# A change to a kernel

A Trainium2 kernel in raw Bass. Each change is traced through the code before it is run; then its result is given, and at the end why.

## The inputs

The reference program's inputs, by name, type and shape:

~~~text
x: float32 [4, 1024, 512]
cond_1024: float32 [4, 512]
L0_cond_ln_g: float32 [512]
L0_cond_ln_b: float32 [512]
L0_cond_Wg: float32 [512, 512]
L0_cond_bg: float32 [512]
L0_cond_Wb: float32 [512, 512]
L0_cond_bb: float32 [512]
L0_cond_Wqkv: float32 [1536, 512]
L0_cond_bqkv: float32 [1536]
L0_cond_Wp: float32 [512, 512]
L0_cond_bp: float32 [512]
L0_cond_W1: float32 [2048, 512]
L0_cond_b1: float32 [2048]
L0_cond_W2: float32 [512, 2048]
L0_cond_b2: float32 [512]
~~~

## The kernel

This version passes the check below. Parts that the changes do not touch are left out, as marked.

~~~python
from contextlib import ExitStack
import concourse.bass as bass
from concourse import mybir
ALU = mybir.AluOpType
ACT = mybir.ActivationFunctionType
AX = mybir.AxisListType
F32 = mybir.dt.float32
FR = mybir.dt.float32r
F16 = mybir.dt.float16
BF16 = mybir.dt.bfloat16
EPS = 1e-05
SPLIT = [(0, 0), (0, 1), (1, 0)]
PROJECTED = {(0, "start"): [(0, 0, 0, 6)], (0, "end"): [(1, 0, 0, 6)],
             (2, "end"): [(2, 0, 0, 6)], (3, "mid"): [(2, 1, 0, 3)], (3, "end"): [(2, 1, 3, 6)]}
for _fill in range(3, 9):
    PROJECTED[4 * _fill - 7, "end"] = [(_fill, 0, 0, 4)]
    PROJECTED[4 * _fill - 6, "mid"] = [(_fill, 0, 4, 6)]
    PROJECTED[4 * _fill - 6, "end"] = [(_fill, 1, 0, 2)]
    PROJECTED[4 * _fill - 5, "mid"] = [(_fill, 1, 2, 4)]
    PROJECTED[4 * _fill - 5, "end"] = [(_fill, 1, 4, 6)]
PROJECTED[29, "end"] = [(9, 0, 0, 6)]
PROJECTED[30, "mid"] = [(9, 1, 0, 3)]
PROJECTED[30, "end"] = [(9, 1, 3, 6)]
EVACUATED = {0: 0, 1: 1, 2: 4, 3: 8, 4: 12, 5: 16, 6: 20, 7: 24, 8: 28, 9: 31}
PROJECTED_SHORT = {}
# ... lines 26 to 31 left out
EVACUATED_SHORT = {8: 27, 9: 31}
LN_STEP = {5: 0, 7: 1}
OUT_STATS_STEP = {29: 0}
OUT_STATS_LATE = 2
OUT_STATS_SHORT = {28: 0, 31: 1}
PAIR_ADD_STEP = {1: 2, 2: 3, 5: 0, 6: 1}
OUT_SCALE_STEP = {31: 0}
OUT_FINISH_LATE = {3: 0, 11: 1}
OUT_SCALE_LATE = {7: 1}
RESIDUAL_STEP = {12: 0, 24: 1}
NORM_SCALE_STEP = {15: 0, 20: 1}
NORM_GAIN_STEP = {16: 0, 28: 1}
OUT_NORM_STEP = {19: 0, 24: 1}
OUT_LOW_STEP = {23: 0, 27: 1}
OUT_HIGH_STEP = {22: 0, 25: 1}
LATE_SHORT = {1: 0, 3: 1}
RESIDUAL_SHORT = {15: 0, 16: 1}
OUT_NORM_SHORT = {18: 0, 19: 1}
OUT_LOW_SHORT = {21: 0, 23: 1}
OUT_SCALE_SHORT = {29: 0}
OUT_FINISH_SHORT = {31: 0}
OUT_HIGH_SHORT = {19: 0, 21: 1}
V_STORE_STEP = {22: 0, 26: 1}
RECIP_STEP = 9
RECIP_STORE_STEP = 10
RESIDUAL_LOAD_STEP = 1
OUT_LOAD_STEP = 14
def conditioned_attention(nc, x, cond, ln_g, ln_b, Wg, bg, Wb, bb, Wqkv, bqkv, Wp, bp, out):
    B, N, D = x.shape
    HD = 32
    H = D // HD
    DC = D // 128
    NV = B * H
    NT = B * N // 128
    ITERS = NV // 4
    PAIRS = NT // 2
    LEAD = N // 256 + 1
    QW = N // 4
    ROOT = float(D) ** 0.5
    SLOTS = 8
    LAST_TILES = PAIRS - LEAD
    FIRST_OUTS = H // 4
    END = ITERS - FIRST_OUTS
    x_rows = x.rearrange("b n d -> (b n) d")
    out_rows = out.rearrange("b n d -> (b n) d")
    qk_d = nc.dram_tensor("qk_scratch", [4, B, D, N], F32, kind="Internal").ap()
    v_d = nc.dram_tensor("v_scratch", [NV, 128, N // 128, HD], F32, kind="Internal").ap()
    att_d = nc.dram_tensor("att_scratch", [B, D, N], F32, kind="Internal").ap()
    rcp_d = nc.dram_tensor("rcp_scratch", [B, H, N], F32, kind="Internal").ap()
    gb_d = nc.dram_tensor("gain_bias_scratch", [PAIRS, 2, D], F32, kind="Internal").ap()
    mark_d = nc.dram_tensor("mark_scratch", [2, 1, 16], F32, kind="Internal").ap()
# ... lines 83 to 89 left out
    with ExitStack() as ctx:
        def sb(name, shape, dt=F32):
            return ctx.enter_context(nc.sbuf_tensor(name, shape, dt))
        def sem(name):
            return ctx.enter_context(nc.semaphore(name))
        ps_st = ctx.enter_context(nc.psum_tensor("ps_st", [128, 3, 512], F32))
        ps_a = ctx.enter_context(nc.psum_tensor("ps_a", [128, 2, 512], F32))
        ps_o = ctx.enter_context(nc.psum_tensor("ps_o", [128, 512], F32))
        ps_s = ctx.enter_context(nc.psum_tensor("ps_s", [128, 512], F32))
        ps_w = ctx.enter_context(nc.psum_tensor("ps_w", [128, 512], F32))
# ... lines 100 to 118 left out
        o_stage = sb("o_stage", [128, 2, 512])
# ... lines 120 to 174 left out
        pv_done = sem("pv_done")
        pair_added = sem("pair_added")
        sum_done = sem("sum_done")
        o_taken = sem("o_taken")
        s_taken = sem("s_taken")
        rcp_done = sem("rcp_done")
        rcp_out = sem("rcp_out")
        att_out = [sem(f"att_out{s}") for s in range(2)]
# ... lines 183 to 227 left out
        LAST = ITERS - 1
        LATE = END - 1
        PRE_LOAD_STEP = {11 + 2 * t: t for t in range(8)}
        PRE_NORM_STEP = {13 + 2 * t: t for t in range(8)}
        PRE_HIGH_STEP = {14 + 2 * t: t for t in range(8)}
        PRE_LOW_STEP = {15 + 2 * t: t for t in range(8)}
        PRE_MM_STEP = {16 + 2 * t: t for t in range(8)}
        PRE_ADD_STEP = {17 + 2 * t: t for t in range(8)}
        ACC_LOAD_STEP = {2: 0, 3: 1, 5: 2, 6: 3, 12: 4, 15: 5, 16: 6, 18: 7}
        ACC_ADD_STEP = {9: 0, 10: 1, 11: 2, 13: 3, 22: 4, 24: 5, 25: 6, 27: 7}
        LATE_MM_STEP = {8: 0, 10: 1}
        LATE_SUM_STEP = {9: 0, 11: 1}
        LATE_HIGH_STEP = {4: 0, 5: 1}
        ATT_LAST = 128 * ((NV - 4) // 2) + 64
        FIN_ORDER = [0, 2, 4, 6, 1, 3, 5, 7]
        ACT_TILES = (2, 5)
        FIN_LAST = [((ACT_TILES.index(n) + 1 if n in ACT_TILES else n + 1 - sum(m < n for m in ACT_TILES)),
                     2 * sum(m < n for m in ACT_TILES)) for n in range(8)]
        ONE = 1
        start_at_one = [*qk_out, *v_out, rcp_out, out_summed, out_pool]
        PAIR_BEFORE = 8
        OUT_BEFORE = 2
        def need(eng, semaphore, value):
            if not isinstance(value, int) or value > 0:
                eng.wait_ge(semaphore, value)
# ... lines 253 to 257 left out
        NG = 2 * DC
# ... lines 259 to 262 left out
        ST_BANK = [0, 1, 2] * 5 + [1]
        ST_AFTER = [r - 3 for r in range(15)] + [13]
        ST_AFTER[0:3] = [12 - 16, 15 - 16, 14 - 16]
        A_LEAD = 16 + 8 + 1
        def lead_item(k):
            return ([(0, q) for q in range(16)] + [(1, q) for q in range(4)] + [(0, 16)]
                    + [(1, q) for q in range(4, 8)])[k]
        LEAD_STAGE = dict(enumerate((f, part) for f in range(2, 8) for part in range(2)))
        LEAD_STEPS = 15
        LEAD_SPAN = {s + 2: (2 * s, 2 * s + 2) for s in range(9)} | {
            11: (18, 20), 12: (20, 21), 13: (21, 23), 14: (23, 25)}
        def ring_items(k):
            if k < 4:
                return [(2 * k, 1, 8 + 2 * k), (2 * k + 1, 1, 9 + 2 * k)]
            items = {4: [(8, 2, 0), (9, 2, 1), (10, 1, 16)], 5: [(11, 2, 2), (12, 2, 3)],
                     6: [(13, 2, 4), (14, 2, 5)], 7: [(15, 2, 6), (16, 2, 7)]}
            return items[k]
        def ring_uses(i, s, k, last):
            uses = []
            for pos, ahead, item in ring_items(k):
                if last and s + ahead > 3:
                    continue
                gone = 2 if last and s == 2 and item == 16 else 0
                uses.append((i + (s + ahead) // 4, (s + ahead) % 4, item,
                             A_LEAD + 17 * (4 * i + s) + pos - gone, (A_LEAD + 17 * s + pos) % 2))
            return uses
        def evacuated(stages, step):
            stage = stages.get(step - 1)
            return stage[0] if stage and (stage[1] == 1 or stage[0] < 2) else None
        TAKEN_AT = {step: fill for fill, step in EVACUATED.items()}
        TAKEN_SHORT = {step: fill for fill, step in EVACUATED_SHORT.items()}
        SUM_SLOT = [2, 3, 6, 7]
        W_BANK = [ps_st[:, 0, :], ps_st[:, 1, :], ps_st[:, 2, :], ps_s[:]]
        LEAD_BANK = W_BANK + [ps_st[:, 0, :], ps_st[:, 1, :], ps_w[:], ps_o[:]]
        LEAD_BEFORE = [4 - 8, 5 - 8, 2 - 8, 3 - 8, 0, 1, 6 - 8, 7 - 8]
        def bank_of(fill, lead):
            return LEAD_BANK[fill] if lead else ps_w[:]
        def qk_slot(fill, part, lead):
            if lead and fill > 3:
                return p32[:, fill - 2, part * 512:(part + 1) * 512].bitcast(FR)
            return qkT_s[:, fill % 2, part, :]
        FIN_BANK = [ps_st[:, 0, :], ps_st[:, 1, :], ps_st[:, 2, :], ps_a[:, 0, :], ps_a[:, 1, :], ps_w[:], ps_s[:], ps_o[:]]
        RING_ALL = max(use[3] for s in range(4) for k in range(8) for use in ring_uses(LAST, s, k, True)) + 1
        block = ctx.enter_context(nc.Block())
        @block.sync
        def _(sp):
            def load_gain(dst, dst_sem, pair):
                src = gb_d[bass.ds(pair, 1), :, :].rearrange("a c d -> a (c d)")
                sp.dma_start(dst[:].rearrange("p c d -> p (c d)"),
                             src.to_broadcast([128, 2 * D])).then_inc(dst_sem, 16)
# ... lines 313 to 336 left out
            def at_tile(tiles, T):
                per = N // 128
                part = tiles[bass.ds(T // per, 1), bass.ds(T % per, 1)]
                return part.rearrange("b t p c n -> (b t p) c n")
            def load_x(pair, a):
                sp.dma_start(x_tile[:, a, :], x_rows[bass.ds((2 * pair + a) * 128, 128), :]).then_inc(x_in[a], 16)
            def store_rows(pair, fill, lead=False):
                w, half = (fill - 2) // 2, fill % 2
                per = N // 256
                sp.wait_ge(tile_ev, 8 * pair + fill + 1 + PAIR_BEFORE)
                for part in range(2):
                    dst = qk_pairs[2 * w + part, bass.ds(pair // per, 1), bass.ds(pair % per, 1), :, 2 * half:2 * half + 2, :]
                    sp.dma_start(dst.rearrange("b t p c n -> (b t p) c n"),
                                 qk_slot(fill, part, lead).bitcast(F32).rearrange("p (c n) -> p c n", n=256)
                                 ).then_inc(qk_out[half], 16)
            def store_v(pair, a):
                sp.wait_ge(tile_ev, 8 * pair + 7 + a + PAIR_BEFORE)
                sp.dma_start(at_tile(v_tiles, 2 * pair + a), v_parts[:, a]).then_inc(v_out[a], 16)
            def wait_pairs(pairs):
                for s in range(2):
                    sp.wait_ge(qk_out[s], 64 * pairs + ONE)
                    sp.wait_ge(v_out[s], 16 * pairs + ONE)
            def load_stacks(v, s):
                for row, part in ((0, 0), (1, 0), (2, 1)):
                    sp.dma_start(q_stack[row * HD:(row + 1) * HD, s, :].bitcast(F32),
                                 qk_heads[part, bass.ds(v, 1)].rearrange("a d n -> (a d) n")).then_inc(qk_in[s], 16)
                for row, part in ((0, 2), (1, 3), (2, 2)):
                    sp.dma_start(k_stack[row * HD:(row + 1) * HD, s, :].bitcast(F32),
                                 qk_heads[part, bass.ds(v, 1)].rearrange("a d n -> (a d) n")).then_inc(qk_in[s], 16)
            def load_v(v, s):
                sp.dma_start(v_head[:, s, :, :], v_d[bass.ds(v, 1)].rearrange("a p t c -> (a p) t c")
                             ).then_inc(v_in[s], 16)
            def store_row(v, s):
                sp.wait_ge(max_chain, 3 * v + 3)
                for part in range(2):
                    sp.dma_start(q_stack[96 + part:97 + part, s, :].bitcast(F32),
                                 max_rows[:, s % 2, part, :].bitcast(F32)).then_inc(row_in[s % 2], 16)
            def store_att(v, s):
                slot = s % 2
                sp.wait_ge(o_taken, v + 1)
                for e in range(4):
                    sp.dma_start(att_heads[bass.ds(v, 1), e].rearrange("v d n -> (v d) n"),
                                 o_stage[HD * e:HD * e + HD, slot, 0:QW]).then_inc(att_out[slot], 16)
            def store_sums(v, s):
                slot = s % 2
                sp.wait_ge(s_taken, v + 1)
                for e in range(4):
                    sp.dma_start(sum_t[HD * e:HD * e + HD, s, :], o_stage[HD * e:HD * e + 1, slot, QW:2 * QW]
                                 ).then_inc(att_out[slot], 16)
            def store_recips(i):
                sp.wait_ge(rcp_done, i + 1)
                sp.dma_start(rcp_heads[bass.ds(i, 1)].rearrange("a p s j -> (a p) s j"), rcp_t[:]).then_inc(rcp_out, 16)
            def load_att(pair, a):
                sp.wait_ge(out_lo, 2 * (pair - 1) + a + 1 + OUT_BEFORE)
                sp.dma_start(att_t[:, a], at_tile(att_tiles, 2 * pair + a)).then_inc(att_in[a], 16)
            def load_scale(pair, a):
                sp.wait_ge(out_normed, 2 * (pair - 1) + a + 1 + OUT_BEFORE)
                per = N // 128
                T = 2 * pair + a
                part = rcp_tiles[bass.ds(T // per, 1), bass.ds(T % per, 1)]
                for s in range(4):
                    sp.dma_start(scale_t[32 * s:32 * s + 32, a],
                                 part[:, :, s].rearrange("b t c n -> (b t) c n").to_broadcast([32, DC, 128])
                                 ).then_inc(scale_in[a], 16)
            def load_residual(pair, a):
                sp.wait_ge(out_summed, 2 * pair + ONE)
                sp.dma_start(res_t[:, a, :], x_rows[bass.ds((2 * pair + a) * 128, 128), :]).then_inc(res_in[a], 16)
            def load_acc(t):
                if t == 0:
                    sp.wait_ge(tile_mm, 8 * PAIRS)
                T = 2 * END + t
                sp.dma_start(acc[t], x_rows[T * 128:(T + 1) * 128, :]).then_inc(acc_in[t // 4], 16)
            def load_pre(t):
# ... lines 410 to 419 left out
                T = 2 * END + t
# ... lines 421 to 425 left out
            def store_fin(v, s):
                slot = s % 2
                sp.wait_ge(end_normed, s + 1)
                for e in range(4):
                    sp.dma_start(fin_t[HD * s:HD * s + HD, e * QW:(e + 1) * QW], o_stage[HD * e:HD * e + HD, slot, 0:QW]
                                 ).then_inc(att_out[slot], 16)
            sp.wait_ge(ln_pool, 8)
            load_gain(gq_s, gq_in, 1)
# ... lines 434 to 464 left out
            for a in range(2):
                store_v(LEAD - 1, a)
            def iteration(i, tiles, norms, outs, first=False, last=False, gather=False):
                pair = i - FIRST_OUTS
                for s in range(4):
                    u = 4 * i + s
                    for k in range(8):
                        step = 8 * s + k
                        if step == 0:
# ... lines 474 to 478 left out
                            wait_pairs(i + LEAD if tiles else PAIRS)
                        if k == 1 and not (last and s > 0):
                            need(sp, st_ready, 16 * u)
                            load_stacks(u + 3, (s + 3) % 4)
                        if k == 4 and not (first and s == 0) and not (last and s > 0):
                            store_att(u - 1, (s + 3) % 4)
                        if k == 4 and not (last and s > 0):
                            need(sp, pv_done, 4 * u)
                            load_v(u + 3, (s + 3) % 4)
                        if k == 5 and not (last and s == 3):
                            store_row(u + 1, (s + 1) % 4)
                        if k == 7 and last and s > 0:
                            store_fin(u - 1, (s + 3) % 4)
                        elif k == 7 and not (first and s == 0):
                            store_sums(u - 1, (s + 3) % 4)
                        if outs and step == RESIDUAL_LOAD_STEP:
                            for a in range(2):
                                load_residual(pair, a)
                        if step == RECIP_STORE_STEP and not first:
                            store_recips(i - 1)
                        if last and step == 0:
# ... lines 500 to 507 left out
                        if last and step in PRE_LOAD_STEP:
                            load_pre(PRE_LOAD_STEP[step])
                        if outs and step == OUT_LOAD_STEP and not last:
                            sp.wait_ge(out_pool, 10 * pair + ONE)
                            load_gain(go_s, go_in, pair)
# ... lines 513 to 516 left out
                        if tiles:
# ... lines 518 to 520 left out
                            if step in V_STORE_STEP:
                                store_v(i + LEAD, V_STORE_STEP[step])
            iteration(0, True, True, False, first=True)
            with sp.Fori(1, FIRST_OUTS) as i:
                iteration(i, True, True, False)
# ... lines 526 to 537 left out
            for n, t in enumerate(FIN_ORDER):
                sp.wait_ge(fin_ready, n + 1)
                T = 2 * END + t
# ... lines 541 to 545 left out
        def _(pe):
            f_ident = ident[:]
            def split_product(dst, left, right, count=range(12)):
                for n in count:
                    c, (lp, rp) = n // 3, SPLIT[n % 3]
                    mm = pe.matmul(dst, left[:, lp, c, :], right[:, rp, c, :], start=(n == 0), stop=(n == 11))
                return mm
# ... lines 553 to 575 left out
            def stage(pair, fill, part, lead=False, lo=0, hi=6):
                bank = bank_of(fill, lead)
                if part == 0 and lo == 0:
                    before = LEAD_BEFORE[fill] if lead else fill - 1
                    pe.wait_ge(tile_ev, 8 * pair + before + 1 + PAIR_BEFORE)
                if fill < 2:
                    pe.wait_ge(ln_pool, 8 * pair + 4 * fill + 4)
# ... lines 583 to 600 left out
            def out_part(pair, a, part, lo=0, hi=6):
                P = 2 * pair + a
                if part == 0 and lo == 0:
                    pe.wait_ge(out_lo, P + 1 + OUT_BEFORE)
                    pe.wait_ge(out_summed, P + ONE)
                mm = split_product(ps_w[:], oT_s[:, a], wp_s[:], range(6 * part + lo, 6 * part + hi))
                if part == 1 and hi == 6:
                    mm.then_inc(out_projected, 1)
            def a_item(g, s, item, m, parity):
                v = 4 * g + s
                need(pe, a_used, m - 1)
                if item == 16:
                    pe.wait_ge(max_chain, 3 * v + 1)
                    pe.transpose(ps_a[0:8, parity, 0:128], neg_max[:, s % 2, :], f_ident).then_inc(a_ready, 1)
                    return
                t, half = item // 2, item % 2
                if item == 0:
                    pe.wait_ge(qk_in[s], 96 * g + 96)
                pe.matmul(ps_a[:, parity, :], q_stack[0:96, s, t * 128:(t + 1) * 128],
                          k_stack[0:96, s, half * 512:(half + 1) * 512], start=True, stop=True).then_inc(a_ready, 1)
            def turned_scores(g, s, k, e):
                if k == 0 and e == 0:
                    pe.wait_ge(row_in[s % 2], 64 * g + 32 * (s // 2) + 32)
                    if isinstance(g, int) and (g, s) == (0, 0):
                        pe.wait_ge(ones_set, 1)
                        pe.wait_ge(tile_ev, 8 * (LEAD - 1) + 6 + PAIR_BEFORE)
                need(pe, exp_done, 64 * g + 16 * s + ST_AFTER[2 * k + e] + 1)
                pe.matmul(ps_st[:, ST_BANK[2 * k + e], :], k_stack[0:98, s, k * 128:(k + 1) * 128],
                          q_stack[0:98, s, e * 512:(e + 1) * 512], start=True, stop=True).then_inc(st_ready, 1)
            def weighted(g, s, k):
                v = 4 * g + s
                if k == 0:
                    pe.wait_ge(v_in[s], 16 * g + 16)
                    if isinstance(g, int) and (g, s) == (0, 0):
                        pe.wait_ge(tile_ev, 8 * LEAD + PAIR_BEFORE)
                    need(pe, o_taken, v)
                if k % 2 == 0:
                    pe.wait_ge(exp_done, 64 * g + 16 * s + 2 * k + 4)
                for e in range(4):
                    mm = pe.matmul(ps_o[HD * e:HD * e + HD, 0:QW], v_head[:, s, k, :], p32[:, k, e * QW:(e + 1) * QW],
                                   start=(k == 0), stop=(k == 7))
                if k % 2:
                    mm.then_inc(pv_done, 1)
            def pair_sums(g, s, j):
                v = 4 * g + s
                if j == 0:
                    need(pe, s_taken, v)
                pe.wait_ge(pair_added, 16 * g + 4 * s + j + 1)
                for e in range(4):
                    mm = pe.matmul(ps_s[HD * e:HD * e + HD, 0:QW], root_s[:], p32[:, SUM_SLOT[j], e * QW:(e + 1) * QW],
                                   start=(j == 0), stop=(j == 3))
                mm.then_inc(sum_done, 1)
            def slab_sums(g, s, j):
                v = 4 * g + s
                if j == 0:
                    pe.wait_ge(s_taken, v)
                for k in (2 * j, 2 * j + 1):
                    for e in range(4):
                        mm = pe.matmul(ps_s[HD * e:HD * e + HD, 0:QW], root_s[:], p32[:, k, e * QW:(e + 1) * QW],
                                       start=(k == 0), stop=(k == 7))
                mm.then_inc(sum_done, 1)
            def fin_part(n):
                t = FIN_ORDER[n]
                pe.wait_ge(fin_lo, t % 2 + 1)
                rows = slice(t * 128, (t + 1) * 128)
                for m, (left, rp) in enumerate(((fin_high, 0), (fin_high, 1), (fin_low, 0))):
                    mm = pe.matmul(FIN_BANK[n], left[:, rows], wp_s[:, rp, DC - 1, :], start=False, stop=(m == 2))
                mm.then_inc(fin_projected, 1)
            def pre_part(t):
                pe.wait_ge(pre_low, t + 1)
                if t == 0:
                    pe.wait_ge(out_summed, 2 * END + ONE)
                else:
                    pe.wait_ge(pre_added, t)
                for n in range(9):
                    c, (lp, rp) = n // 3, SPLIT[n % 3]
                    mm = pe.matmul(ps_w[:], oT_s[:, t % 2, lp, c, :], wp_s[:, rp, c, :], start=(n == 0), stop=(n == 8))
                mm.then_inc(pre_projected, 1)
# ... lines 679 to 695 left out
            def iteration(i, tiles, outs, first=False, last=False, turning=False):
                pair = i - FIRST_OUTS
                for s in range(4):
                    for k in range(8):
                        step = 8 * s + k
                        uses = ring_uses(i, s, k, last)
                        def project(at):
                            if last:
                                if at == "end" and step in LATE_MM_STEP:
                                    for part in range(2):
                                        out_part(pair, LATE_MM_STEP[step], part)
                                if at == "end" and step in PRE_MM_STEP:
                                    pre_part(PRE_MM_STEP[step])
                                return
                            for fill, part, lo, hi in (PROJECTED if tiles else PROJECTED_SHORT).get((step, at), ()):
                                if fill < 8 and tiles:
                                    if fill == 0 and outs:
                                        pe.wait_ge(out_summed, 2 * pair + ONE)
                                    stage(i + LEAD, fill, part, lo=lo, hi=hi)
                                elif fill >= 8 and outs:
                                    if (fill, part, lo) == (8, 0, 0):
                                        pe.wait_ge(tile_ev, 8 * (i + LEAD + 1 if tiles else PAIRS) + PAIR_BEFORE)
                                    out_part(pair, fill - 8, part, lo=lo, hi=hi)
# ... lines 719 to 730 left out
                            turned_scores(*after, 1)
                        if last or tiles:
                            for use in uses[2:]:
                                a_item(*use)
                        before = (i - (s == 0), (s - 1) % 4)
                        behind = not (first and s == 0)
                        finishing = turning and s == 0
                        if k == 0 and behind and (tiles or finishing):
                            for j in (0, 1):
                                pair_sums(*before, j)
                            for j in range(4, 8):
                                weighted(*before, j)
                        if k == 4 and behind and (tiles or finishing):
                            for j in (2, 3):
                                pair_sums(*before, j)
                        if k == 4 and tiles:
                            for j in range(4):
                                weighted(i, s, j)
                        if k % 2 and not tiles:
                            for j in (k - 3, k - 2):
                                if j >= 0:
                                    weighted(i, s, j)
                                elif not finishing:
                                    weighted(*before, j + 8)
                            if turning and s == 0 and k == 7:
                                for j in (0, 1):
                                    slab_sums(i, s, j)
                            elif turning and s == 1 and k == 1:
                                for j in (2, 3):
                                    slab_sums(*before, j)
                            elif not finishing:
                                slab_sums(*(before if k == 1 else (i, s)), (k - 3) // 2 % 4)
                        project("end")
                        if not last and not tiles:
                            for use in uses[2:]:
                                a_item(*use)
                        project("last")
            iteration(0, True, False, first=True)
            with pe.Fori(1, FIRST_OUTS) as i:
                iteration(i, True, False)
            with pe.Fori(FIRST_OUTS, LAST_TILES - 1) as i:
                iteration(i, True, True)
            iteration(LAST_TILES - 1, True, True)
            iteration(LAST_TILES, False, True, turning=True)
            with pe.Fori(LAST_TILES + 1, ITERS - 1) as i:
                iteration(i, False, True)
            iteration(ITERS - 1, False, True, last=True)
            for k in range(6, 8):
                weighted(ITERS - 1, 3, k)
            slab_sums(ITERS - 1, 3, 3)
            pe.wait_ge(pre_added, 8)
            for n, t in enumerate(FIN_ORDER):
                if n == 0:
                    pe.wait_ge(exp_done, 16 * NV)
                if n == 3:
                    pe.wait_ge(a_used, RING_ALL)
# ... lines 787 to 794 left out
        def _(act):
            for c in range(len(chunks)):
                kind, w, part, _ = chunks[c]
                act.wait_ge(w_turned, c + 1)
                bank = W_BANK[c % 4].rearrange("p (c n) -> p c n", c=DC)
                if kind == "g":
# ... lines 801 to 804 left out
                if c == NG - 1:
                    act.wait_ge(cond_turned, 1)
                    nc.scalar.activation(condT[:].rearrange("p c n -> p (c n)"), ps_w[:, 0:4 * DC], ACT.Copy
                                         ).then_inc(cond_ready, 1)
            act.wait_ge(s_bias, 64)
            def tile_high(pair, fill, lead=False):
                bank = bank_of(fill, lead)
                act.wait_ge(tile_mm, 8 * pair + fill + 1)
                if fill < 2:
                    nc.scalar.activation(hT_s[:, 0, :, fill * 128:(fill + 1) * 128],
                                         bank.rearrange("p (c n) -> p c n", c=DC), ACT.Copy).then_inc(tile_hi, 1)
                    return
                w, half = (fill - 2) // 2, fill % 2
                act.wait_ge(qk_out[half], 64 * pair + (0 if lead else 32 * w) + ONE)
                for c in range(2):
                    high = nc.scalar.activation(qk_slot(fill, 0, lead)[:, c * 256:(c + 1) * 256], bank[:, c * 256:(c + 1) * 256],
                                                ACT.Identity, bias=bqk_s[:, 2 * half + c, w:w + 1])
                high.then_inc(tile_hi, 1)
            def out_high(pair, a):
                act.wait_ge(out_normed, 2 * pair + a + 1 + OUT_BEFORE)
                act.wait_ge(out_projected, 2 * (pair - 1) + a + 1 + OUT_BEFORE)
                nc.scalar.activation(oT_s[:, a, 0], att_t[:, a], ACT.Copy).then_inc(out_hi, 1)
            def take_out(v, s, end=False):
                act.wait_ge(pv_done, 4 * v + 4)
                if not (isinstance(v, int) and v < 2):
                    act.wait_ge(att_out[s % 2], ATT_LAST if end else 128 * (v // 2))
                nc.scalar.activation(o_stage[:, s % 2, 0:QW], ps_o[:, 0:QW], ACT.Copy).then_inc(o_taken, 1)
            def take_sums(v, s):
                act.wait_ge(sum_done, 4 * v + 4)
                nc.scalar.activation(o_stage[:, s % 2, QW:2 * QW], ps_s[:, 0:QW], ACT.Copy).then_inc(s_taken, 1)
            def pre_split(t):
                act.wait_ge(pre_normed, t + 1)
                if t < 2:
                    act.wait_ge(out_projected, 2 * LATE + t + 1 + OUT_BEFORE)
                else:
                    act.wait_ge(pre_projected, t - 1)
                nc.scalar.activation(oT_s[:, t % 2, 0, 0:DC - 1], att_t[:, t % 2, 0:DC - 1], ACT.Copy).then_inc(pre_high, 1)
            def exps(i, step, paired):
                n, k = 64 * i + 2 * step, step % 8
                j = 2 * (k // 4) + k % 2 if paired else k // 2
                freed = 16 * i + 4 * (step // 8) + j - 3
                for e in range(2):
                    act.wait_ge(st_ready, n + e + 1)
                    if e == 0:
                        need(act, pair_added if paired and k not in SUM_SLOT else sum_done, freed)
                    nc.scalar.activation(p32[:, k, e * 512:(e + 1) * 512], ps_st[:, ST_BANK[2 * k + e], :], ACT.Exp
                                         ).then_inc(exp_done, 1)
            for a in range(2):
                tile_high(0, a, lead=True)
            with act.Fori(0, LEAD - 1) as p:
                for fill in range(2, 6):
                    tile_high(p, fill, lead=True)
                for a in range(2):
                    tile_high(p + 1, a, lead=True)
            for fill in range(2, 6):
                tile_high(LEAD - 1, fill, lead=True)
            def iteration(i, tiles, outs, first=False, last=False, turning=False):
                pair = i - FIRST_OUTS
                for step in range(32):
                    s, k = step // 8, step % 8
                    fill = TAKEN_AT.get(step) if tiles else None
                    if first and step == 2:
                        for half in range(2):
                            act.wait_ge(qk_out[half], 64 * LEAD + ONE)
                    if fill in (0, 1):
                        tile_high(i + LEAD, fill)
                    paired = tiles or (turning and s == 0)
                    exps(i, step, paired)
                    if k == 2 and not (first and s == 0):
                        take_out(4 * i + s - 1, (s + 3) % 4, end=last and s == 3)
                    if k == (6 if paired else 2) and not (first and s == 0):
                        take_sums(4 * i + s - 1, (s + 3) % 4)
                    if fill in (2, 3, 4, 5):
                        tile_high(i + LEAD, fill)
                    highs = LATE_HIGH_STEP if last else OUT_HIGH_STEP if tiles else OUT_HIGH_SHORT
                    if outs and step in highs:
                        out_high(pair, highs[step])
                    if last and step in PRE_HIGH_STEP:
                        pre_split(PRE_HIGH_STEP[step])
            iteration(0, True, False, first=True)
            with act.Fori(1, FIRST_OUTS) as i:
                iteration(i, True, False)
            with act.Fori(FIRST_OUTS, LAST_TILES - 1) as i:
                iteration(i, True, True)
            iteration(LAST_TILES - 1, True, True)
            iteration(LAST_TILES, False, True, turning=True)
            with act.Fori(LAST_TILES + 1, ITERS - 1) as i:
                iteration(i, False, True)
            iteration(ITERS - 1, False, True, last=True)
            for half in range(2):
                act.wait_ge(fin_normed, half + 1)
                for e in range(2, 4):
                    nc.scalar.dma_start(fin_t[3 * HD:4 * HD, e * QW + half * 128:e * QW + half * 128 + 128],
                                        o_stage[HD * e:HD * e + HD, 1, half * 128:half * 128 + 128]).then_inc(fin_in[half], 16)
            for half in range(2):
                for slot in range(2):
                    act.wait_ge(att_out[slot], ATT_LAST + 64 * (1 - slot))
                act.wait_ge(fin_in[half], 64)
                parts = [rows.rearrange("p (e h n) -> p e h n", h=2, n=128)[:, :, half] for rows in (fin_high, fin_t)]
                nc.scalar.activation(parts[0], parts[1], ACT.Copy).then_inc(fin_hi, 1)
            for n, t in enumerate(FIN_ORDER):
                if n in ACT_TILES:
                    act.wait_ge(fin_scaled, ACT_TILES.index(n) + 1)
                    nc.scalar.activation(acc[t], FIN_BANK[n], ACT.Identity, scale=fin_std[:, n, 1:2], bias=fin_nb[:, n:n + 1])
                    nc.scalar.activation(fin_copy[ACT_TILES.index(n)], FIN_BANK[n], ACT.Copy).then_inc(fin_act, 1)
        @block.vector
        def _(dve):
            V = nc.vector
# ... lines 913 to 918 left out
            def stats(rows, bn, mv, done):
                V.bn_stats(bn, rows)
                dve.drain()
                V.bn_aggr(mv, bn).then_inc(done, 1)
            def tile_stats(pair, a):
                dve.wait_ge(x_in[a], 16 * pair + 16)
                need(dve, ln_pool, 8 * (pair - 1) + 4 * a + 4)
                stats(x_tile[:, a, :], bn_t[:, a, :], mv_t[:, a, :], ln_stat)
            for a in range(2):
# ... lines 928 to 946 left out
            def take(pair, fill, lead=False):
                bank = bank_of(fill, lead)
                if fill < 2:
                    dve.wait_ge(tile_hi, 6 * pair + fill + 1)
                    high, low = (hT_s[:, e, :, fill * 128:(fill + 1) * 128] for e in range(2))
                    V.tensor_tensor(low, bank.rearrange("p (c n) -> p c n", c=DC), high.bitcast(F32), ALU.subtract
                                    ).then_inc(tile_ev, 1)
                elif fill < 6:
                    w, half = (fill - 2) // 2, fill % 2
                    dve.wait_ge(tile_hi, 6 * pair + fill + 1)
# ... lines 957 to 969 left out
            def recips(i):
                for half in range(2):
                    dve.wait_ge(att_out[half], 256 * (i + 1))
                dve.wait_ge(rcp_out, 16 * i + ONE)
                V.reciprocal(rcp_t[:], sum_t[:]).then_inc(rcp_done, 1)
            def out_sum(pair, a):
                P = 2 * pair + a
                dve.wait_ge(out_projected, P + 1 + OUT_BEFORE)
                dve.wait_ge(res_ready, P + 1)
                dve.wait_ge(out_pool, 10 * pair + ONE)
                V.tensor_tensor(h1_t[:, a, :], ps_w[:], res_t[:, a, :], ALU.add).then_inc(out_summed, 1)
            def out_stats(P, a):
                dve.wait_ge(out_summed, P + 1 + ONE)
                stats(h1_t[:, a, :], obn_t[:, a, :], omv_t[:, a, :], out_stat)
            def pre_sum(t):
                dve.wait_ge(pre_projected, t + 1)
                if t == 0:
                    dve.wait_ge(acc_ready, 8)
                V.tensor_tensor(acc[t], ps_w[:], acc[t], ALU.add).then_inc(pre_added, 1)
            def end_norm(v, s):
                dve.wait_ge(o_taken, v + 1)
                dve.wait_ge(s_taken, v + 1)
                rows, sums = o_stage[:, s % 2, 0:QW], o_stage[:, s % 2, QW:2 * QW]
                V.reciprocal(sums, sums).then_inc(fin_chain, 1)
                dve.wait_ge(fin_chain, s + 1)
                V.tensor_tensor(rows, rows, sums, ALU.mult).then_inc(end_normed, 1)
            def last_norm():
                dve.wait_ge(pv_done, 4 * NV)
                dve.wait_ge(sum_done, 4 * NV)
                dve.wait_ge(att_out[1], ATT_LAST)
                for half in range(2):
                    cols = slice(half * 128, half * 128 + 128)
# ... lines 1002 to 1011 left out
            def fin_stats(n):
                dve.wait_ge(fin_projected, n + 1)
                V.bn_stats(fin_bn[:, n, :], FIN_BANK[n])
                dve.drain()
                V.bn_aggr(fin_mv[:, n, :], fin_bn[:, n, :]).then_inc(fin_stat, 1)
            def fin_rows(n):
                t = FIN_ORDER[n]
                dve.wait_ge(fin_pow, n // 2 + 1)
                if n in ACT_TILES:
                    V.tensor_tensor(fin_nb[:, n:n + 1], fin_std[:, n, 0:1], fin_std[:, n, 1:2], ALU.mult).then_inc(fin_scaled, 1)
                    return
                V.scalar_tensor_tensor(out=acc[t], in0=FIN_BANK[n], scalar=fin_std[:, n, 0:1], in1=gq_s[:, 0, :],
                                       op0=ALU.add, op1=ALU.mult).then_inc(fin_chain, 1)
                done = 6 + n - sum(m < n for m in ACT_TILES)
                dve.wait_ge(fin_chain, done)
                V.scalar_tensor_tensor(out=acc[t], in0=acc[t], scalar=fin_std[:, n, 1:2], in1=FIN_BANK[n],
                                       op0=ALU.mult, op1=ALU.add).then_inc(fin_y, 1)
            def ring_item(s, item, m, parity):
                dve.wait_ge(a_ready, m + 1)
                V.tensor_reduce(half_max[:, s % 2, item:item + 1], ps_a[:, parity, :], AX.X, ALU.max).then_inc(a_used, 1)
            def ring_row(g, s, m, parity):
                dve.wait_ge(a_ready, m + 1)
                need(dve, row_in[s % 2], 64 * g + 32 * (s // 2))
                row = ps_a[0:8, parity, 0:128]
                V.tensor_copy(max_rows[:, s % 2, 0, :], row).then_inc(max_chain, 1)
                dve.wait_ge(max_chain, 12 * g + 3 * s + 2)
                V.tensor_tensor(max_rows[:, s % 2, 1, :], row, max_rows[:, s % 2, 0, :].bitcast(F32), ALU.subtract
                                ).then_inc(max_chain, 1)
                dve.wait_ge(max_chain, 12 * g + 3 * s + 3)
                dve.sem_inc(a_used, 1)
            def max_negated(g, s, m_last):
                dve.wait_ge(a_used, m_last + 1)
                V.tensor_reduce(neg_max[:, s % 2, :], half_max[:, s % 2, :].rearrange("p (t h) -> p t h", h=2), AX.X, ALU.max,
                                negate=True).then_inc(max_chain, 1)
# ... lines 1046 to 1054 left out
            for step in range(LEAD_STEPS):
# ... lines 1056 to 1063 left out
                fill = evacuated(LEAD_STAGE, step)
                if fill is not None:
                    take(LEAD - 1, fill, lead=True)
                if step in (2, 5):
                    tile_stats(LEAD, step // 3)
            def iteration(i, tiles, norms, outs, first=False, last=False, late=True, closing=False):
                pair = i - FIRST_OUTS
                for s in range(4):
                    for k in range(8):
                        step = 8 * s + k
                        uses = ring_uses(i, s, k, last)
                        def ring(some):
                            for g, sa, item, m, parity in some:
                                if item == 16:
                                    ring_row(g, sa, m, parity)
                                else:
                                    ring_item(sa, item, m, parity)
# ... lines 1081 to 1091 left out
                        if tiles and fill in range(2, 8):
                            take(i + LEAD, fill)
                        if step == RECIP_STEP and not first:
                            recips(i - 1)
                        if outs:
# ... lines 1097 to 1106 left out
                        if outs and tiles and late and step == OUT_STATS_LATE:
                            out_stats(2 * pair - 1, 1)
                        stats_at = OUT_STATS_SHORT if not tiles or closing else OUT_STATS_STEP
                        if outs and step in stats_at and not last:
                            a = stats_at[step]
                            out_stats(2 * pair + a, a)
            iteration(0, True, True, False, first=True)
            with dve.Fori(1, FIRST_OUTS) as i:
                iteration(i, True, True, False)
# ... lines 1116 to 1131 left out
        def _(pool):
            G = nc.gpsimd
# ... lines 1134 to 1148 left out
            def power(mv, std, chain):
                G.tensor_tensor(std[:, 1:2], mv[:, 1:2], eps_s[:, 0:1], ALU.add)
                G.tensor_tensor(std[:, 0:1], zero_s[:, 0:1], mv[:, 0:1], ALU.subtract)
                pool.drain()
                G.tensor_tensor(std[:, 1:2], std[:, 1:2], minus_half[:, 0:1], ALU.pow).then_inc(chain, 1)
                pool.drain()
            def norm_scale(pair, a):
                pool.wait_ge(ln_stat, 2 * pair + a + 1)
                need(pool, tile_mm, 8 * (pair - 1) + a + 1)
                power(mv_t[:, a, :], std_t[:, a, :], ln_pool)
                G.tensor_scalar(h_tile[:, a, :], x_tile[:, a, :], std_t[:, a, 0:1], std_t[:, a, 1:2], ALU.add, ALU.mult
                                ).then_inc(ln_pool, 1)
            def norm_gain(pair, a):
                h = h_tile[:, a, :]
                pool.wait_ge(ln_pool, 8 * pair + 4 * a + 2)
                pool.wait_ge(gq_in, 16 * pair + 16)
                G.tensor_tensor(h, h, gq_s[:, 0, :], ALU.mult).then_inc(ln_pool, 1)
                pool.wait_ge(ln_pool, 8 * pair + 4 * a + 3)
                G.tensor_tensor(h, h, gq_s[:, 1, :], ALU.add).then_inc(ln_pool, 1)
            def out_norm(pair, a):
                pool.wait_ge(att_in[a], 16 * pair + 16)
                pool.wait_ge(scale_in[a], 64 * pair + 64)
                G.tensor_tensor(att_t[:, a], att_t[:, a], scale_t[:, a], ALU.mult).then_inc(out_normed, 1)
            def out_low(pair, a):
                pool.wait_ge(out_hi, 2 * pair + a + 1)
                G.tensor_tensor(oT_s[:, a, 1], att_t[:, a], oT_s[:, a, 0].bitcast(F32), ALU.subtract).then_inc(out_lo, 1)
            def residual(pair, a):
                pool.wait_ge(res_in[a], 16 * pair + 16)
                G.tensor_tensor(res_t[:, a, :], res_t[:, a, :], bp_s[:], ALU.add).then_inc(res_ready, 1)
            def out_scale(pair, a, count, gains=None):
                pool.wait_ge(out_stat, 2 * pair + a + 1)
                pool.wait_ge(y_out[a], 16 * pair + 16)
                power(omv_t[:, a, :], ostd_t[:, a, :], out_pool)
                y = y_t[:, a, :]
                G.tensor_scalar(y, h1_t[:, a, :], ostd_t[:, a, 0:1], ostd_t[:, a, 1:2], ALU.add, ALU.mult
                                ).then_inc(out_pool, 1)
                pool.wait_ge(out_pool, count + 2)
                pool.wait_ge(go_in, 16 * pair + 16 if gains is None else gains)
                G.tensor_tensor(y, y, go_s[:, 0, :], ALU.mult).then_inc(out_pool, 1)
            def out_finish(pair, a, count):
                y = y_t[:, a, :]
                pool.wait_ge(out_pool, count + 3)
                G.tensor_tensor(y, y, go_s[:, 1, :], ALU.add).then_inc(out_pool, 1)
                pool.wait_ge(out_pool, count + 4)
                G.tensor_tensor(y, y, h1_t[:, a, :], ALU.add).then_inc(out_pool, 1)
                pool.wait_ge(out_pool, count + 5)
                G.dma_start(out_rows[bass.ds((2 * pair + a) * 128, 128), :], y).then_inc(y_out[a], 16)
            def acc_add(t):
                pool.wait_ge(acc_in[t // 4], 64)
                G.tensor_tensor(acc[t], acc[t], bp_s[:], ALU.add).then_inc(acc_ready, 1)
            def pre_norm(t):
                pool.wait_ge(pre_in[t % 2], 80 * (t // 2) + 80)
                rows = att_t[:, t % 2, 0:DC - 1]
                G.tensor_tensor(rows, rows, scale_t[:, t % 2, 0:DC - 1], ALU.mult).then_inc(pre_normed, 1)
            def pre_rest(t):
                pool.wait_ge(pre_high, t + 1)
                both = oT_s[:, t % 2, :, 0:DC - 1]
                G.tensor_tensor(both[:, 1], att_t[:, t % 2, 0:DC - 1], both[:, 0].bitcast(F32), ALU.subtract).then_inc(pre_low, 1)
# ... lines 1207 to 1234 left out
            def fin_power(m):
                pool.wait_ge(fin_stat, 2 * m + 2)
                both = slice(2 * m, 2 * m + 2)
                G.tensor_tensor(fin_std[:, both, 1], fin_mv[:, both, 1], eps_s[:], ALU.add)
                G.tensor_tensor(fin_std[:, both, 0], zero_s[:], fin_mv[:, both, 0], ALU.subtract)
                pool.drain()
                G.tensor_tensor(fin_std[:, both, 1], fin_std[:, both, 1], minus_half[:], ALU.pow).then_inc(fin_pow, 1)
            def fin_last(n, taken, count):
                t = FIN_ORDER[n]
                if n in ACT_TILES:
                    pool.wait_ge(fin_act, taken)
                    G.tensor_tensor(acc[t], acc[t], gq_s[:, 0, :], ALU.mult).then_inc(fin_pool, 1)
                    pool.wait_ge(fin_pool, count + 1)
                    G.tensor_tensor(acc[t], acc[t], fin_copy[ACT_TILES.index(n)], ALU.add).then_inc(fin_pool, 1)
                    pool.wait_ge(fin_pool, count + 2)
                else:
                    pool.wait_ge(fin_y, taken)
                G.tensor_tensor(acc[t], acc[t], gq_s[:, 1, :], ALU.add).then_inc(fin_ready, 1)
            def pair_add(g, s, j):
                slot = SUM_SLOT[j]
                pool.wait_ge(pv_done, 16 * g + 4 * s + 2 * (j // 2) + 2)
                G.tensor_tensor(p32[:, slot, :], p32[:, slot - 2, :], p32[:, slot, :], ALU.add).then_inc(pair_added, 1)
            def norm(pair, a):
                norm_scale(pair, a)
                norm_gain(pair, a)
# ... lines 1260 to 1267 left out
            def finish_late(pair, part):
                count = 10 * pair + 5 + ONE
                if part == 0:
                    out_scale(pair, 1, count)
                else:
                    out_finish(pair, 1, count)
            def iteration(i, tiles, norms, outs, first=False, late=True, gather=False):
                pair = i - FIRST_OUTS
                ahead = i + LEAD
                for step in range(32):
                    s, k = step // 8, step % 8
                    if k in PAIR_ADD_STEP and (tiles or (gather and s == 0 and k < 4)):
                        j = PAIR_ADD_STEP[k]
                        if j < 2:
                            pair_add(i, s, j)
                        elif not (first and s == 0):
                            pair_add(i - (s == 0), (s - 1) % 4, j)
                    if outs and late and tiles:
# ... lines 1286 to 1331 left out
NAMES = ["x", "cond_1024"] + ["L0_cond_" + n for n in (
    "ln_g", "ln_b", "Wg", "bg", "Wb", "bb", "Wqkv", "bqkv", "Wp", "bp")]
def kernel(**inputs):
# ... lines 1335 to 1339 left out
    for name in NAMES:
        a = np.ascontiguousarray(inputs[name])
        arrays[f"in_{name}"] = a
        args.append(nc.dram_tensor(f"in_{name}", a.shape, mybir.dt.from_np(a.dtype), kind="ExternalInput").ap())
    out = nc.dram_tensor("out_y", inputs["x"].shape, F32, kind="ExternalOutput").ap()
# ... lines 1345 to 1348 left out
~~~

## The check

Each version is built for the chip and then run in the instruction-level simulator with its race detector on. The run must end, and the outputs must be finite and agree with the reference within bounds. A version can fail by a data race, a semaphore race, a deadlock, NaN or inf, wrong values, a read of memory that it has not written, or a refusal by the build. The simulator fills memory that was never written with NaN and refuses most reads of bytes that still belong to an earlier tile.

## Change 1, to the kernel above

~~~diff
--- before.py
+++ after.py
@@ -752,14 +752,13 @@
                                     weighted(i, s, j)
                                 elif not finishing:
                                     weighted(*before, j + 8)
-                            if turning and s == 0 and k == 7:
+                            if finishing and k == 7:
                                 for j in (0, 1):
                                     slab_sums(i, s, j)
-                            elif turning and s == 1 and k == 1:
-                                for j in (2, 3):
-                                    slab_sums(*before, j)
-                            elif not finishing:
-                                slab_sums(*(before if k == 1 else (i, s)), (k - 3) // 2 % 4)
+                        if k % 2 == 0 and not tiles and not finishing:
+                            if turning and (s, k) == (1, 0):
+                                slab_sums(*before, 2)
+                            slab_sums(*(before if k == 0 else (i, s)), (k - 2) // 2 % 4)
                         project("end")
                         if not last and not tiles:
                             for use in uses[2:]:
@@ -829,8 +828,10 @@
                 if not (isinstance(v, int) and v < 2):
                     act.wait_ge(att_out[s % 2], ATT_LAST if end else 128 * (v // 2))
                 nc.scalar.activation(o_stage[:, s % 2, 0:QW], ps_o[:, 0:QW], ACT.Copy).then_inc(o_taken, 1)
-            def take_sums(v, s):
+            def take_sums(v, s, end=False):
                 act.wait_ge(sum_done, 4 * v + 4)
+                if not (isinstance(v, int) and v < 2):
+                    act.wait_ge(att_out[s % 2], ATT_LAST if end else 128 * (v // 2))
                 nc.scalar.activation(o_stage[:, s % 2, QW:2 * QW], ps_s[:, 0:QW], ACT.Copy).then_inc(s_taken, 1)
             def pre_split(t):
                 act.wait_ge(pre_normed, t + 1)
@@ -839,14 +840,19 @@
                 else:
                     act.wait_ge(pre_projected, t - 1)
                 nc.scalar.activation(oT_s[:, t % 2, 0, 0:DC - 1], att_t[:, t % 2, 0:DC - 1], ACT.Copy).then_inc(pre_high, 1)
-            def exps(i, step, paired):
+            def exps(i, step, paired, deferred=False):
                 n, k = 64 * i + 2 * step, step % 8
                 j = 2 * (k // 4) + k % 2 if paired else k // 2
                 freed = 16 * i + 4 * (step // 8) + j - 3
                 for e in range(2):
                     act.wait_ge(st_ready, n + e + 1)
                     if e == 0:
-                        need(act, pair_added if paired and k not in SUM_SLOT else sum_done, freed)
+                        if paired:
+                            need(act, sum_done if k in SUM_SLOT else pair_added, freed)
+                        else:
+                            need(act, pv_done, freed)
+                            if deferred:
+                                need(act, sum_done, freed)
                     nc.scalar.activation(p32[:, k, e * 512:(e + 1) * 512], ps_st[:, ST_BANK[2 * k + e], :], ACT.Exp
                                          ).then_inc(exp_done, 1)
             for a in range(2):
@@ -869,11 +875,11 @@
                     if fill in (0, 1):
                         tile_high(i + LEAD, fill)
                     paired = tiles or (turning and s == 0)
-                    exps(i, step, paired)
+                    exps(i, step, paired, deferred=turning and s == 1)
                     if k == 2 and not (first and s == 0):
                         take_out(4 * i + s - 1, (s + 3) % 4, end=last and s == 3)
-                    if k == (6 if paired else 2) and not (first and s == 0):
-                        take_sums(4 * i + s - 1, (s + 3) % 4)
+                    if k == (6 if paired else 1) and not (first and s == 0):
+                        take_sums(4 * i + s - 1, (s + 3) % 4, end=last and s == 3)
                     if fill in (2, 3, 4, 5):
                         tile_high(i + LEAD, fill)
                     highs = LATE_HIGH_STEP if last else OUT_HIGH_STEP if tiles else OUT_HIGH_SHORT
~~~

### Trace

1. Hunks in order.
- PE `iteration`, non-tile branch: the sums move from odd to even `k`, ahead of `weighted`. They touch `ps_s`, `p32`, `sum_done` and `s_taken`.
- `take_sums`: gains `end` and a wait on `att_out[s % 2]`. It writes the `o_stage` columns QW:2QW.
- `exps`: the guard on overwriting `p32` becomes `pv_done` when unpaired, plus `sum_done` when `deferred`.
- ACT `iteration`: unpaired `take_sums` moves from k=2 to k=1, ahead of `take_out`. `deferred` is set for `turning and s == 1`.

2. Is each sum group issued exactly once, and in order?
In the plain case `(k - 2) // 2 % 4` gives 3 at k=0 (for `before`), 0 at k=2, 1 at k=4 and 2 at k=6.
In the turning iteration, s=0 has `finishing` true. `pair_sums(*before, ...)` runs at k=0 and k=4, then groups 0 and 1 run at k=7. At s=1, k=0, group 2 of `before` runs, then group 3.
At the end, the last k=6 issues group 2, and the unchanged tail issues `slab_sums(ITERS - 1, 3, 3)`. That is four increments per head, with start on slab 0 and stop on slab 7.

3. `slab_sums` has no `exp_done` wait of its own. Formerly `weighted` preceded it, waiting for `64 * g + 16 * s + 2 * k + 4`. What now protects the read of `p32`?
At k=2 the group reads slabs 0 and 1, which need head-relative count 4. `weighted(i, s, 0)`, which waits for that, only comes at k=3.
Earlier in the same step PE issues `turned_scores(*after, 1)`. The definition of `after` is in the left-out part of `iteration`.
If `after` is the following step, then at k=2 the index r is 7, `ST_AFTER` is 4, and the wait is for 5, which covers 4. At k=4, r=11 waits for 9 against 8. At k=6, r=15 waits for 14 against 12.
At k=0, r=3 waits for one exp of the new head, so all 16 of the old head have finished. If `after` were the current step, k=2 would wait for only 3, one short.
The name, and SP storing the next head's row at k=5, fit the following step. The printed lines do not prove it, and this stays a residual risk.

4. The tail has no following step. Is its sum covered?
`weighted(ITERS - 1, 3, 6)` waits for 16 exps of the last head before `slab_sums` group 3. The removed coupling does not reach this place.

5. Does `pv_done` alone protect the overwrite of `p32`?
`freed` is 4v+j-3, the count after group j of head v-1. In the plain case PE issues sum j at k=2j+2 and `weighted` 2j and 2j+1 at k=2j+3. For j=3 these are k=0 and k=1 of the next head.
The Trainium skill's TensorE page states that matmuls start and end in program order, so this `pv_done` increment follows the sum's reads.
For the second slab of the pair, `freed` is the same and the argument holds.

6. The turning head reverses that order: `weighted` 0 to 5 run at k=3, 5 and 7, while sums 0 and 1 come at k=7 and sums 2 and 3 at s=1, k=0. Could exps of s=1 overwrite unread slabs?
With `deferred=turning and s == 1` they wait for `sum_done` too, at 4v-3 up to 4v. At s=2 the slabs being freed belong to s=1, which has the plain order.
The paired expression chooses the same semaphore as before: `sum_done` for slots 2, 3, 6, 7, otherwise `pair_added`.

7. Can these waits form a cycle?
In turning s=1, exp 0 needs sum 0, issued by PE at s=0, k=7. That sum waits for `s_taken` v, which ACT supplies at k=6 of s=0 after `pair_sums` 2 and 3, issued at PE k=4. Exps 4 to 7 need sums 2 and 3 from s=1, k=0, and `pv_done` up to group 3 from k=1.
In the plain case ACT at k=1 waits for group 3, which PE issues at k=0. If PE must first pass scores r=3, they need only exp 0, which ACT runs before `take_sums`. PE at k=2 then waits for `s_taken`. Scores r=7 need an exp of ACT k=2, which follows `take_sums`. No edge points back.

8. Is `ps_s` safe while ACT reads it?
`slab_sums` group 0 still waits for `s_taken >= v`, and `take_sums` waits for `sum_done` at `4 * v + 4`. No later sum is issued between them. `weighted` uses `ps_o`, another bank, guarded by `o_taken`.

9. `take_sums` now runs before `take_out`, so the earlier `att_out` wait no longer covers it. Does the new wait give the right count?
Each stored head adds 64 from `store_att` and 64 from `store_sums` to its slot. For head 42 (slot 0), 21 earlier even heads give 2688 = 128*(42//2).
For NV=128, last s=1 takes head 124 with 7936. Last s=2 takes head 125, slot 1, with 128*62 = 7936, whose final part is `store_sums` of head 123 at last s=0, k=7. Last s=3 takes head 126, slot 0: 124//2 = 62 heads plus the 64 of `store_fin` for head 124 make 8000, which is `ATT_LAST`.

10. At last s=3 the target columns were also rewritten by DVE in `end_norm`. `store_fin` waits for `end_normed`, so 8000 implies that both the reciprocal and the multiply are over. SP issues that store at step 15, and ACT waits at step 25, one step before the old wait.

11. Can another increment satisfy the new `att_out` wait?
In unpaired code, `store_att(v)` needs `o_taken`, given after `take_sums`, and `store_sums(v)` stands behind `store_att(v)` on SP.
In paired code `take_out` comes first at k=2, so `store_att(v)` may be adding to the semaphore at k=6. The same ACT stream already met the identical threshold at k=2, however, so the later wait depends on no new increment.

12. Does earlier `s_taken` let `sum_t` be overwritten before `recips` reads it?
SP passes `store_recips` at step 10, which waits for `rcp_done`, before `store_sums` of the new slot 0 at step 15. SP's issue order with that wait closes it.

13. Operands, shapes and engines are unchanged, and no memory is added.
The counts, overwrite guards and staging waits close. The riskiest access is the sum's read of fresh `p32` slabs at even `k`, closed by `need(eng exp_done)` inside `turned_scores` (`ST_AFTER[2 * k + e] + 1`) if `after` is the next step. A data race would be the first failure otherwise. The forecast is a pass.

Verdict before the run: it passes the check (chance of passing: 83 in 100).

### Result

The version passed the check. It also gave the right result on a Trainium2 chip.

## Why change 1 passed

A near version failed with a data race:

~~~text
RaceCondition: Single-core race (core 0)
WRITE(o_stage) without proper synchronization with prior op READ(o_stage) that updates att_out0 to 2768, but this WRITE only waited on att_out0 >= 2688. The prior op is SDMA packets on HWDGE queue of SP (qSPDynamicHW) engines 0,1,2,3,4,5,6,7,8,9,10,11,12,13,14,15 (#1105 on engine 0).
Prior Instruction I-1469 :  SP DMACopy wait:S[s_taken]>=43 out=[dt.float32@sum_t_set+16:[[32, 32], [1, 1], [1, 8]]] in=[dt.float32@o_stage_set+256:[[1024, 1], [8, 32], [1, 8]]] queue=qSPDynamicHW mode=Copy oob_is_err=True cce_op=AluOpType.bypass single_packet=False ant_dge_precooked=False  update:S[att_out0]+=16
[cut]
~~~

From that version to this one:

~~~diff
--- before.py
+++ after.py
@@ -829,6 +829,8 @@
                     act.wait_ge(att_out[s % 2], ATT_LAST if end else 128 * (v // 2))
                 nc.scalar.activation(o_stage[:, s % 2, 0:QW], ps_o[:, 0:QW], ACT.Copy).then_inc(o_taken, 1)
-            def take_sums(v, s):
+            def take_sums(v, s, end=False):
                 act.wait_ge(sum_done, 4 * v + 4)
+                if not (isinstance(v, int) and v < 2):
+                    act.wait_ge(att_out[s % 2], ATT_LAST if end else 128 * (v // 2))
                 nc.scalar.activation(o_stage[:, s % 2, QW:2 * QW], ps_s[:, 0:QW], ACT.Copy).then_inc(s_taken, 1)
             def pre_split(t):
@@ -878,5 +880,5 @@
                         take_out(4 * i + s - 1, (s + 3) % 4, end=last and s == 3)
                     if k == (6 if paired else 1) and not (first and s == 0):
-                        take_sums(4 * i + s - 1, (s + 3) % 4)
+                        take_sums(4 * i + s - 1, (s + 3) % 4, end=last and s == 3)
                     if fill in (2, 3, 4, 5):
                         tile_high(i + LEAD, fill)
~~~

`o_stage` is where this could most easily have broken. Unpaired `take_sums` now runs at k=1, ahead of `take_out` at k=2, so the slot's `att_out` wait in `take_out` no longer covers the write of columns QW:2*QW. SP may still be reading those columns in `store_sums`.

The added `act.wait_ge(att_out[s % 2], ATT_LAST if end else 128 * (v // 2))` restores that cover.

The near version's message fits exactly. The read waits for `s_taken>=43`, so it is `store_sums` of head 42. The 21 earlier even heads give 21*128 = 2688, `store_att(42)` adds 64, and the first sums DMA adds 16, which makes 2768. The write had waited only for 2688, the threshold of `take_out(42)`.

The writer is not named. It is likely `take_sums` for head 44, the next user of slot 0. This version makes it wait for 128*22 = 2816, the full count for head 42. The rule comes from the code's counts and the message; the Trainium skill's DMA page likewise counts data as landed only at the full increment.

The `p32` guards also hold: plain sums precede the `weighted` products that raise `pv_done`, and the skill has matmuls complete in program order. The turned head adds `sum_done`.

The trace in hindsight. Step 9 decided it: it saw that `take_out` no longer covers the staging write and checked the restored threshold.

Its "For NV=128" likely has the wrong size. Head 44 is the first unpaired take only if `LAST_TILES` is 11, so `PAIRS` is 16 and NV 64. The last-iteration heads are then 60, 61 and 62, with thresholds 3840, 3840 and 3904, not 7936, 7936 and 8000. The same balance holds, in step 10 too.

Step 13 quotes "need(eng exp_done)"; the code has `need(pe, exp_done, ...)`. It also ranks `p32` as riskiest, while the near run failed on `o_stage`.

Step 3 rests on the left-out definition of `after`. The simulator pass supports that ordering there, without showing the line.

To carry over. When a copy into a shared staging slot is moved ahead of another copy on the same engine, list the semaphore waits it inherited from that copy. Recount whether its own wait covers every outstanding DMA read of the slot, at the first moved trip and the last.
